# A change to a kernel

A Trainium2 kernel in raw Bass. Each change is traced through the code before it is run; then its result is given, and at the end why.

## The inputs

From the reference program:

~~~python
kernel_name = 'mk_metaformer_d2_conv_nchw512_r2_2c0a2f'
~~~

The reference program's inputs, by name, type and shape:

~~~text
x: float32 [4, 256, 32, 32]
L0_conv_norm_g: float32 [256]
L0_conv_norm_b: float32 [256]
L0_conv_in_proj_w: float32 [256, 64]
L0_conv_conv_w: float32 [128, 4]
L0_conv_conv_b: float32 [128]
L0_conv_x_proj_w: float32 [36, 128]
L0_conv_dt_proj_w: float32 [128, 4]
L0_conv_dt_proj_b: float32 [128]
L0_conv_A_log: float32 [128, 16]
L0_conv_D_param: float32 [128]
L0_conv_out_proj_w: float32 [64, 128]
L0_conv_proj_w: float32 [256, 256]
L0_conv_proj_b: float32 [256]
L0_conv_skip_scale: float32 [1]
L0_ffn_kernel: float32 [256, 256]
L0_ffn_bias: float32 [256]
L0_ffn_input_scale: float32 [1]
L0_ffn_kernel_scale: float32 [1]
L0_ffn_output_grad_scale: float32 [1]
L1_conv_gn_gamma: float32 [256]
L1_conv_gn_beta: float32 [256]
L1_conv_wq: float32 [256, 256]
L1_conv_bq: float32 [256]
L1_conv_wk: float32 [256, 256]
L1_conv_bk: float32 [256]
L1_conv_wv: float32 [256, 256]
L1_conv_bv: float32 [256]
L1_conv_wp: float32 [256, 256]
L1_conv_bp: float32 [256]
L1_ffn_gate_w: float32 [8, 256]
L1_ffn_w1: float32 [8, 1024, 256]
L1_ffn_b1: float32 [8, 1024]
L1_ffn_w2: float32 [8, 256, 1024]
L1_ffn_b2: float32 [8, 256]
~~~

## The kernel

This version passes the check below. Parts that the changes do not touch are left out, as marked.

~~~python
from contextlib import ExitStack
import concourse.bass as bass
from concourse import mybir
F32 = mybir.dt.float32
BF16 = mybir.dt.bfloat16
U32 = mybir.dt.uint32
ALU = mybir.AluOpType
ACT = mybir.ActivationFunctionType
AX_X = mybir.AxisListType.X
P = 128
B, C, L = 4, 256, 1024
CT = C // P
NH = 2
HL = L // NH
NC = 4
DM = C // NC
DI = 128
NS = 16
TAPS = 4
NI = NC * NS
NB = L // P
E = 8
HID = 1024
HB = HID // P
LNS = 5
FP8_MAX = 448.0
# ... lines 27 to 32 stand in the diff
RING = 4
R_DIF, R_CHOSEN, R_ALL = 12, 13, 40
def build_front(nc, t, x3_dram, xm_rows, logits):
    with ExitStack() as ctx:
        def sb(name, shape, dt=F32):
            return ctx.enter_context(nc.sbuf_tensor(f"{name}_sb", shape, dt))
        def sem(name):
            return ctx.enter_context(nc.semaphore(name))
        psum = ctx.enter_context(nc.psum_tensor("psum", [P, 8, 512], F32))
        ident = sb("ident", [P, P])
        mean_w = sb("mean_w", [P, P])
        group_w = sb("group_w", [P, P])
        sel = sb("sel", [P, 2 * NS, P], BF16)
        in_w = sb("in_w", [P, 2, 2 * DI])
        conv_in_w = sb("conv_in_w", [P, 2, TAPS, DI])
        xproj_dt = sb("xproj_dt", [4, DI])
        dtw = sb("dtw", [4, DI])
        dt_w = sb("dt_w", [P, DI])
        bc_w = sb("bc_w", [P, P])
        outp_w = sb("outp_w", [P, DM])
        proj_w = sb("proj_w", [P, CT, C])
        ffn_w = sb("ffn_w", [P, CT, C])
        ffn_q = sb("ffn_q", [P, CT, C], BF16)
        qk_w = sb("qk_w", [P, CT, 2 * C])
        v_w = sb("v_w", [P, CT, C])
        p_w = sb("p_w", [P, CT, C])
        gate_w = sb("gate_w", [P, CT, E])
        qk_b = sb("qk_b", [P, 2 * C])
        cols = sb("cols", [P, 24])
        NG, NBB, PB, FB, GG, GB, BV, BP_ = (cols[:, 2 * i:2 * i + 2] for i in range(8))
        dcols = sb("dcols", [P, 4])
        scal = sb("scal", [P, 8])
        alog = sb("alog", [P, NS])
        a_neg = sb("a_neg", [P, NS])
        fbias_b = sb("fbias_b", [P, CT], BF16)
        fbias = sb("fbias", [P, CT])
# ... lines 69 to 74 stand in the diff
        X = sb("X", [P, CT, L])
        X1 = sb("X1", [P, CT, L])
        X2 = sb("X2", [P, CT, L])
        T = sb("T", [P, CT, L])
        SQ = sb("SQ", [P, CT, L])
        STD = sb("STD", [P, L])
        RSTD = sb("RSTD", [P, L])
        PAD = 4
        XN = sb("XN", [P, CT, PAD + L])
        XC = sb("XC", [P, NC, L])
        SZ = sb("SZ", [P, NC, L])
        DT = sb("DT", [P, NC, L])
        DTX = sb("DTX", [P, NC, L])
        BCS = sb("BCS", [P, NC, L], BF16)
# ... lines 89 to 91 left out
        HC = sb("HC", [P, 2, L])
        YF = sb("YF", [P, L])
        YM = T
        sel_f32 = XC[:, :, :].rearrange("p c l -> p (c l)").rearrange("p (s m) -> p s m", m=P)
# ... lines 96 to 101 stand in the diff
        V = SZ[:, 0:2, :]
        CTXT = SZ[:, 2:4, :]
        XG = DT[:, 0:2, :]
        H5 = DT[:, 2:4, :]
        ATT = DTX[:, 0, 0:2 * C].rearrange("p (a d) -> p a d", a=CT)
        ATTT = DTX[:, 1, 0:2 * C].rearrange("p (a d) -> p a d", a=CT)
# ... lines 108 to 111 left out
        def halves(ap):
            return ap.rearrange("p (h n) -> p h n", h=NH)
        w_loaded = sem("w_loaded")
        prep_dve = sem("prep_dve")
        prep_act = sem("prep_act")
# ... lines 117 to 128 stand in the diff
        pj_ready = sem("pj_ready"); x1_done = sem("x1_done")
        q_step = sem("q_step"); ff_ready = sem("ff_ready"); ff_done = sem("ff_done"); x2_done = sem("x2_done")
        g_sum_ready = sem("g_sum_ready"); g_mean_ready = sem("g_mean_ready"); g_cent = sem("g_cent")
        g_sq_ready = sem("g_sq_ready"); g_var_ready = sem("g_var_ready"); g_std_ready = sem("g_std_ready")
        g_step = sem("g_step"); xg_ready = sem("xg_ready")
        qk_ready = sem("qk_ready"); qk_done = sem("qk_done"); v_ready = sem("v_ready"); v_done = sem("v_done")
        sc_ready = sem("sc_ready"); sm_step = sem("sm_step"); sm_exp = sem("sm_exp"); att_done = sem("att_done")
        at_ready = sem("at_ready"); at_done = sem("at_done"); cx_ready = sem("cx_ready"); cx_done = sem("cx_done")
        po_ready = sem("po_ready"); xh_done = sem("xh_done"); x3_done = sem("x3_done")
        stored = sem("stored")
        tm_ready = sem("tm_ready"); tm_done = sem("tm_done"); gate_ready = sem("gate_ready"); gate_done = sem("gate_done")
        block = ctx.enter_context(nc.Block())
        loads = [
            (ident[:, :], t["c_ident"]), (mean_w[:, :], t["c_mean"]), (group_w[:, :], t["c_group"]),
            (sel_f32, t["c_sel"]), (conv_rep[:, :, :], t["conv_rep"]),
            (xproj_dt[:, :], t["xproj"][0:4, :]), (dtw[:, :], t["dtwT"]),
            (in_w[0:DM, 0, :], t["in_wT"]), (in_w[DM:P, 1, :], t["in_wT"]),
            (bc_w[:, :], t["bc_wT"]), (outp_w[:, :], t["outpT"]),
            (proj_w[:, :, :], t["projT"]), (ffn_w[:, :, :], t["ffn_k"]),
            (qk_w[:, :, 0:C], t["wqT"]), (qk_w[:, :, C:2 * C], t["wkT"]), (v_w[:, :, :], t["wvT"]),
            (p_w[:, :, :], t["wpT"]), (gate_w[:, :, :], t["gateT"]), (qk_b[:, :], t["qk_b"]),
            (cols[:, 0:16], t["cols"]), (dcols[:, 0:3], t["dcols"]), (scal[:, 0:3], t["scal"]),
# ... lines 151 to 153 left out
        @block.sync
        def _(sp):
            for dst, src in loads:
                sp.dma_start(dst, src).then_inc(w_loaded, 16)
# ... lines 158 to 164 stand in the diff
                sp.wait_ge(x1_done, b * 4)
                sp.dma_start(X[:, :, :], t["x"][b]).then_inc(x_loaded, 16)
                store(b - 1)
            store(B - 1)
            sp.wait_ge(stored, B * 32)
        @block.tensor
        def _(pe):
            def mm(o, lhsT, rhs, start, stop, **k):
                return nc.tensor.matmul(o, lhsT, rhs, start=start, stop=stop, **k)
# ... lines 174 to 191 stand in the diff
                        for c in range(CT):
                            i = mm(psum[:, bank(2 * o + h), :], w[:, c, o * P:(o + 1) * P],
                                   src[:, c, h * HL:(h + 1) * HL], c == 0, c == CT - 1)
                        i.then_inc(done, 1)
            pe.wait_ge(w_loaded, W_ALL)
            mm(psum[:, 0, 0:DI], xproj_dt[:, :], dtw[:, :], True, True).then_inc(prep_pe, 1)
            pe.wait_ge(prep_dve, PREP_DVE)
            with pe.Fori(0, B) as b:
# ... lines 200 to 234 stand in the diff
                    for h in range(NH):
                        m = mm(psum[:, h, :], sel[:, s, :], BCS[:, c, h * HL:(h + 1) * HL], True, True)
                    m.then_inc(brep_ready, 1)
                def c_rows(c, s, i, first=False):
                    if not first:
                        pe.wait_ge(hc_ready, i)
                    for h in range(NH):
                        m = mm(psum[:, 2 + h, :], sel[:, NS + s, :], BCS[:, c, h * HL:(h + 1) * HL], True, True)
                    m.then_inc(crep_ready, 1)
                def sum_states(slot, i, first, last):
                    pe.wait_ge(hc_ready, i + 1)
                    for h in range(NH):
                        m = mm(psum[:, 4 + h, :], ident[:, :], HC[:, slot, h * HL:(h + 1) * HL], first, last,
                               skip_group_check=True)
                    m.then_inc(ysum_done, 1)
                def out_proj(c):
                    pe.wait_ge(yf_ready, b * NC + c + 1)
                    if c:
                        pe.wait_ge(ym_done, b * NC + c)
# ... lines 254 to 260 left out
                for c in range(NC):
# ... lines 262 to 268 left out
                    if c:
                        pe.wait_ge(y_read, b * NC + c)
# ... lines 271 to 285 left out
                pe.wait_ge(ym_done, b * NC + NC)
# ... lines 287 to 296 left out
                mm(psum[:, 6, 0:2], group_w[:, :], g_sum, True, True).then_inc(g_mean_ready, 1)
                pe.wait_ge(g_sq_ready, b * 2 + 2)
                mm(psum[:, 7, 0:2], group_w[:, :], g_sq, True, True).then_inc(g_var_ready, 1)
                pe.wait_ge(xg_ready, b * 2 + 2)
                for n in range(NB):
                    if n >= 4:
                        pe.wait_ge(qk_done, b * NB + n - 3)
# ... lines 304 to 314 left out
                pe.wait_ge(qk_done, b * NB + NB)
                for a in range(CT):
                    for n in range(NB):
                        i = mm(psum[:, a, 0:C], QKT[:, n, a * P:(a + 1) * P], QKT[:, n, C:2 * C], n == 0, n == NB - 1)
                    i.then_inc(sc_ready, 1)
                pe.wait_ge(att_done, b * 2 + 2)
                for a in range(CT):
                    for d in range(CT):
                        i = nc.tensor.transpose(psum[:, 2, (2 * d + a) * P:(2 * d + a + 1) * P],
                                                ATT[:, a, d * P:(d + 1) * P], ident[:, :])
# ... lines 325 to 327 left out
                for a in range(CT):
                    for h in range(NH):
                        u = 2 * a + h
                        for d in range(CT):
                            i = mm(psum[:, (3 + u) % 6, :], ATTT[:, d, a * P:(a + 1) * P], V[:, d, h * HL:(h + 1) * HL],
                                   d == 0, d == CT - 1)
                        i.then_inc(cx_ready, 1)
                pe.wait_ge(cx_done, b * 4 + 4)
# ... lines 336 to 342 stand in the diff
                                                T[:, c, n * P:(n + 1) * P], ident[:, :])
                    if n % 4 == 3:
                        i.then_inc(tm_ready, 1)
                for n in range(NB):
                    for c in range(CT):
# ... lines 348 to 354 stand in the diff
            def layer_norm(k, b, eps, var_scale=1.0):
                n = (b * LNS + k) * 2
                for h in range(NH):
                    s = slice(h * HL, (h + 1) * HL)
# ... lines 359 to 370 stand in the diff
            act.wait_ge(w_loaded, W_ALL)
# ... lines 372 to 402 stand in the diff
                    def decay(s, d, free):
                        if free is not None:
                            act.wait_ge(h_ready, free)
                        nc.scalar.activation(DA[:, d, :], DT[:, c, :], ACT.Exp,
                                             scale=a_neg[:, bass.ds(s, 1)]).then_inc(da_ready, 1)
                    decay(0, 0, i - 1 if c else None)
                    decay(1, 1, i if c else None)
# ... lines 410 to 424 stand in the diff
                                         accum_out=g_sq[:, c:c + 1]).then_inc(g_sq_ready, 1)
                act.wait_ge(g_var_ready, b + 1)
                nc.scalar.activation(g_std, psum[:, 7, 0:2], ACT.Sqrt, bias=eps5[:, :]).then_inc(g_std_ready, 1)
                for u in range(4):
                    o, h = u // 2, u % 2
                    act.wait_ge(v_ready, b * 4 + u + 1)
                    nc.scalar.activation(V[:, o, h * HL:(h + 1) * HL], psum[:, 4 + u % 2, :], ACT.Identity,
                                         bias=BV[:, o:o + 1]).then_inc(v_done, 1)
                act.wait_ge(sm_step, b * 3 + 2)
                for a in range(CT):
                    nc.scalar.activation(ATT[:, a, :], psum[:, a, 0:C], ACT.Exp, scale=float(C) ** -0.5,
                                         bias=s_neg[:, a:a + 1], accum_out=s_sum[:, a:a + 1]).then_inc(sm_exp, 1)
                act.wait_ge(at_ready, b + 1)
                nc.scalar.activation(ATTT[:, :, :], psum[:, 2, :].rearrange("p (a d) -> p a d", a=CT),
                                     ACT.Copy).then_inc(at_done, 1)
                for u in range(4):
# ... lines 441 to 451 stand in the diff
            v = nc.vector
            def layer_norm(k, b, src, dst):
                n = (b * LNS + k) * 2
                for h in range(NH):
                    s = slice(h * HL, (h + 1) * HL)
                    dve.wait_ge(ln_mean, n + h + 1)
                    v.tensor_tensor(T[:, :, s], src[:, :, s],
# ... lines 459 to 469 stand in the diff
                steps[0] += 1
                i.then_inc(prep_dve, 1)
                dve.wait_ge(prep_dve, steps[0])
            def round_fp8(val, mag, dst, inv_scale, done):
                done(v.tensor_scalar(val, val, inv_scale, FP8_MAX, ALU.mult, ALU.min))
                done(v.tensor_scalar(val, val, -FP8_MAX, None, ALU.max))
                done(v.tensor_scalar(mag.bitcast(U32), val.bitcast(U32), 0x7F800000, None, ALU.bitwise_and))
                done(v.tensor_scalar(mag, mag, FP8_MIN_NORMAL, ROUND_AT, ALU.max, ALU.mult))
                done(v.tensor_tensor(val, val, mag, ALU.add))
                done(v.tensor_tensor(dst, val, mag, ALU.subtract))
            def log1p(n, e, relu, dst):
                lo, r, hi = RSTD[:, :], H[:, 0, :], H[:, 1, :]
                done = [0]
                def step(i):
                    done[0] += 1
                    i.then_inc(sp_step, 1)
                    dve.wait_ge(sp_step, n * SP_STEPS + done[0])
                step(v.scalar_tensor_tensor(lo, e, LOG_SERIES, e, ALU.is_lt, ALU.mult))
                step(v.tensor_scalar(r, lo, -1.0 / 4, None, ALU.mult))
                step(v.scalar_tensor_tensor(r, r, 1.0 / 3, lo, ALU.add, ALU.mult))
                step(v.scalar_tensor_tensor(r, r, -1.0 / 2, lo, ALU.add, ALU.mult))
                step(v.scalar_tensor_tensor(r, r, 1.0, lo, ALU.add, ALU.mult))
                dve.wait_ge(sp_ln, n + 1)
                step(v.scalar_tensor_tensor(hi, e, LOG_SERIES, STD[:, :], ALU.is_ge, ALU.mult))
                step(v.tensor_tensor(r, r, hi, ALU.add))
                v.tensor_tensor(dst, relu, r, ALU.add).then_inc(dt_done, 1)
# ... lines 496 to 501 stand in the diff
            for par in range(2):
                lo = DM * (1 - par)
                prep(v.memset(in_w[lo:lo + DM, par, :], 0.0))
            for par in range(2):
                prep(v.tensor_tensor(conv_in_w[:, par, :, :], in_w[:, par, 0:DI].unsqueeze(1).broadcast_to((P, TAPS, DI)),
                                     conv_rep[:, :, :], ALU.mult))
            dve.wait_ge(prep_pe, 1)
            prep(v.tensor_copy(dt_w[:, :], psum[:, 0, 0:DI]))
            dve.wait_ge(prep_act, 1)
            prep(v.tensor_scalar(a_neg[:, :], a_neg[:, :], -1.0, None, ALU.mult))
            prep(v.reciprocal(scal[:, 3:5], scal[:, 1:3]))
            prep(v.tensor_tensor(scal[:, 5:6], scal[:, 1:2], scal[:, 2:3], ALU.mult))
            prep(v.tensor_copy(fbias_b[:, :], FB))
            prep(v.tensor_copy(fbias[:, :], fbias_b[:, :]))
            fw = SQ[:, 0, 0:CT * C].rearrange("p (c o) -> p c o", c=CT)
            round_fp8(ffn_w[:, :, :], fw, ffn_q[:, :, :], scal[:, 4:5], prep)
            assert steps[0] == PREP_DVE
            with dve.Fori(0, B) as b:
                dve.wait_ge(x_loaded, b * 16 + 16)
# ... lines 521 to 546 stand in the diff
                        dve.wait_ge(h_ready, i - 1)
                    dve.wait_ge(brep_ready, i + 1)
                    v.tensor_tensor(halves(DBX[:, slot, :]), brep, halves(DTX[:, c, :]), ALU.mult).then_inc(dbx_ready, 1)
                def scan(slot, i, again=True):
# ... lines 551 to 554 left out
                    v.tensor_tensor_scan(H[:, slot, :], DA[:, slot, :], DBX[:, slot, :], 0.0, ALU.mult,
                                         ALU.add).then_inc(h_ready, 1)
                def read_out(slot, i):
                    dve.wait_ge(h_ready, i + 1)
                    dve.wait_ge(crep_ready, i + 1)
                    v.tensor_tensor(halves(HC[:, slot, :]), crep, halves(H[:, slot, :]), ALU.mult).then_inc(hc_ready, 1)
                def gate(c):
                    n = b * NC + c
# ... lines 563 to 565 left out
                    v.scalar_tensor_tensor(halves(YF[:, :]), halves(XC[:, c, :]), dcols[:, 2:3], ysum, ALU.mult,
                                           ALU.add).then_inc(y_read, 1)
                    dve.wait_ge(y_read, n + 1)
                    v.tensor_tensor(YF[:, :], YF[:, :], SZ[:, c, :], ALU.mult).then_inc(yf_ready, 1)
                def skip(c):
                    dve.wait_ge(op_ready, b * NC + c + 1)
                    p0 = DM * (c % 2)
                    v.scalar_tensor_tensor(halves(YM[p0:p0 + DM, c // 2, :]), halves(xn[p0:p0 + DM, c // 2, :]),
                                           scal[p0:p0 + DM, 0:1], psum[p0:p0 + DM, 6:8, :], ALU.mult,
                                           ALU.add).then_inc(ym_done, 1)
                drive(0, 0, b0, again=False)
                for c in range(NC):
# ... lines 578 to 595 left out
                    if c + 1 < NC:
# ... lines 597 to 602 left out
                gate(NC - 1)
                skip(NC - 1)
                dve.wait_ge(ym_done, b * NC + NC)
                layer_norm(1, b, YM, T)
                for u in range(4):
                    o, h = u // 2, u % 2
                    s = slice(h * HL, (h + 1) * HL)
                    dve.wait_ge(pj_ready, b * 4 + u + 1)
                    v.scalar_tensor_tensor(X1[:, o, s], psum[:, u, :], PB[:, o:o + 1], X[:, o, s], ALU.add,
# ... lines 612 to 618 stand in the diff
                    i.then_inc(q_step, 1)
                    dve.wait_ge(q_step, b * 6 + qs[0])
                round_fp8(T[:, :, :], SQ[:, :, :], QB, scal[:, 3:4], q_done)
                dve.wait_ge(ff_done, b * 4 + 4)
# ... lines 623 to 629 stand in the diff
                v.tensor_copy(g_mean, psum[:, 6, 0:2]).then_inc(g_step, 1)
                dve.wait_ge(g_step, b * 3 + 1)
                for c in range(CT):
                    v.tensor_scalar(XG[:, c, :], H5[:, c, :], g_mean[:, c:c + 1], None, ALU.subtract).then_inc(g_cent, 1)
                dve.wait_ge(g_std_ready, b + 1)
                v.reciprocal(g_rs, g_std).then_inc(g_step, 1)
                dve.wait_ge(g_step, b * 3 + 2)
                v.tensor_tensor(g_sc, g_rs, GG, ALU.mult).then_inc(g_step, 1)
                dve.wait_ge(g_step, b * 3 + 3)
                for c in range(CT):
                    v.tensor_scalar(XG[:, c, :], XG[:, c, :], g_sc[:, c:c + 1], GB[:, c:c + 1], ALU.mult,
                                    ALU.add).then_inc(xg_ready, 1)
                for n in range(NB):
                    dve.wait_ge(qk_ready, b * NB + n + 1)
                    v.tensor_tensor(QKT[:, n, :], psum[:, n % 4, :], qk_b[:, :], ALU.add).then_inc(qk_done, 1)
                dve.wait_ge(sc_ready, b * 2 + 2)
                v.tensor_reduce(s_max, psum[:, 0:2, 0:C], AX_X, ALU.max).then_inc(sm_step, 1)
                dve.wait_ge(sm_step, b * 3 + 1)
                v.tensor_scalar(s_neg, s_max, -(float(C) ** -0.5), None, ALU.mult).then_inc(sm_step, 1)
                dve.wait_ge(sm_exp, b * 2 + 2)
                v.reciprocal(s_rec, s_sum).then_inc(sm_step, 1)
                dve.wait_ge(sm_step, b * 3 + 3)
                for a in range(CT):
                    v.tensor_scalar(ATT[:, a, :], ATT[:, a, :], s_rec[:, a:a + 1], None, ALU.mult).then_inc(att_done, 1)
                dve.wait_ge(xh_done, b + 1)
                for u in range(4):
                    o, h = u // 2, u % 2
                    s = slice(h * HL, (h + 1) * HL)
                    dve.wait_ge(po_ready, b * 4 + u + 1)
                    v.scalar_tensor_tensor(X2[:, o, s], psum[:, u, :], BP_[:, o:o + 1], X2[:, o, s], ALU.add,
                                           ALU.add).then_inc(x3_done, 1)
# ... lines 661 to 668 stand in the diff
    import numpy as np
    f = {k: np.asarray(v) for k, v in inp.items()}
    a = {}
    def by_tile(w):
        return np.ascontiguousarray(w.reshape(w.shape[0] // P, P, w.shape[1]).transpose(1, 0, 2))
    def cols(v):
        return v.reshape(-1, P).T
    c = "L0_conv_"
    a["x"] = np.ascontiguousarray(f["x"].reshape(B, CT, P, L).transpose(0, 2, 1, 3))
    a["conv_rep"] = np.ascontiguousarray(np.broadcast_to(f[c + "conv_w"].T, (P, TAPS, DI)))
    a["xproj"] = f[c + "x_proj_w"]
    a["dtwT"] = np.ascontiguousarray(f[c + "dt_proj_w"].T)
    a["in_wT"] = np.ascontiguousarray(f[c + "in_proj_w"].T)
    a["bc_wT"] = np.ascontiguousarray(np.tile(f[c + "x_proj_w"][4:36], (4, 1)).T)
    a["outpT"] = np.ascontiguousarray(f[c + "out_proj_w"].T)
    a["projT"] = by_tile(f[c + "proj_w"].T)
# ... lines 685 to 717 left out
def build_moe(nc, t, x3_dram, xm_rows, y_rows, logits, out):
    with ExitStack() as ctx:
        def sb(name, shape, dt=F32):
            return ctx.enter_context(nc.sbuf_tensor(f"{name}_sb", shape, dt))
        def sem(name):
            return ctx.enter_context(nc.semaphore(name))
        psum = ctx.enter_context(nc.psum_tensor("psum_moe", [P, 8, 512], F32))
        ident = sb("m_ident", [P, P])
# ... lines 726 to 732 left out
        before = sb("before", [P, P])
# ... lines 734 to 762 left out
        c_loaded = sem("c_loaded"); w_loaded = sem("w_loaded"); x3_loaded = [sem(f"x3_loaded{k}") for k in range(2)]
        route = sem("route"); route_exp = sem("route_exp"); rank_ready = sem("rank_ready")
        onehot_ready = sem("onehot_ready"); onehot_used = sem("onehot_used"); onehot_hi = sem("onehot_hi"); tab_done = sem("tab_done")
        ix_ready = sem("ix_ready"); indices_there = sem("indices_there")
        xg_ready = [sem(f"xg_ready{k}") for k in range(RING)]
        t1_ready = sem("t1_ready"); xgt_done = sem("xgt_done"); m1_ready = sem("m1_ready"); hg_done = sem("hg_done")
        t2_ready = sem("t2_ready"); gelu_done = sem("gelu_done"); m2_ready = sem("m2_ready"); y_copied = sem("y_copied")
        y_stored = [sem(f"y_stored{k}") for k in range(2)]
        iy_ready = sem("iy_ready"); yg_ready = [sem(f"yg_ready{k}") for k in range(2)]
        o_half = sem("o_half"); o_ready = sem("o_ready"); ot_ready = sem("ot_ready"); o_done = sem("o_done")
        out_stored = sem("out_stored")
# ... lines 774 to 779 left out
        def _(sp):
            for d, s in consts:
                sp.dma_start(d, s).then_inc(c_loaded, 16)
            for e in range(E):
                sp.dma_start(W1[:, e, :, :], t["w1T"][e]).then_inc(w_loaded, 16)
                sp.dma_start(W2[:, e, :, :], t["w2T"][e]).then_inc(w_loaded, 16)
            rows = y_rows.rearrange("(t p) c -> t p c", p=P)
            with sp.Fori(0, NT // 2) as i:
                for k in range(2):
                    sp.wait_ge(y_copied, i * 2 + k + 1)
                    sp.dma_start(rows[i * 2 + k], YS[:, k, :]).then_inc(y_stored[k], 16)
            for k in range(2):
                sp.dma_start(X3[:, k, :, :], x3_dram[k]).then_inc(x3_loaded[k], 16)
            for b in range(B):
                sp.wait_ge(o_done, b * NB + NB)
                sp.dma_start(out[b], X3[:, b % 2, :, :]).then_inc(out_stored, 16)
                if b + 2 < B:
                    sp.wait_ge(out_stored, b * 16 + 16)
                    sp.dma_start(X3[:, b % 2, :, :], x3_dram[b + 2]).then_inc(x3_loaded[b % 2], 16)
            sp.wait_ge(out_stored, B * 16)
        @block.gpsimd
        def _(pool):
            def gather(tile, k):
                nc.gpsimd.tensor_copy(IX[:, k:k + 1], TAB[:, bass.ds(tile, 1)]).then_inc(ix_ready, 1)
                pool.wait_ge(ix_ready, tile + 1)
                pool.sem_inc(indices_there, 1)
                pool.indirect_dma_start(XG[:, k, :], None, xm_rows,
                                        bass.IndirectOffsetOnAxis(ap=IX[:, k:k + 1], axis=0)).then_inc(xg_ready[k], 16)
# ... lines 808 to 816 left out
            def gather_results(n, k):
                for j in range(2):
                    nc.gpsimd.tensor_copy(IY[:, k, j:j + 1], SLOT[:, j, bass.ds(n, 1)]).then_inc(iy_ready, 1)
                pool.wait_ge(iy_ready, n * 2 + 2)
                pool.sem_inc(indices_there, 1)
                for j, y in enumerate((Y1, Y2)):
                    pool.indirect_dma_start(y[:, k, :], None, y_rows,
                                            bass.IndirectOffsetOnAxis(ap=IY[:, k, j:j + 1], axis=0)).then_inc(yg_ready[k], 16)
# ... lines 825 to 831 left out
        def _(pe):
            def mm(o, lhsT, rhs, start, stop, **k):
                return nc.tensor.matmul(o, lhsT, rhs, start=start, stop=stop, **k)
# ... lines 835 to 838 left out
            mm(psum[:, 1, 0:NG_ * E], ones[:, :], flat, True, True).then_inc(rank_ready, 1)
# ... lines 840 to 876 left out
            pe.wait_ge(w_loaded, 2 * E * 16)
# ... lines 878 to 906 left out
        def _(act):
            act.wait_ge(c_loaded, C_ALL)
            act.wait_ge(route, R_DIF)
            nc.scalar.activation(EX[:, :], DIF[:, :], ACT.Exp).then_inc(route_exp, 1)
            act.wait_ge(route, R_ALL)
            def tile_out(tile, k, free):
                e = act.value_load(TE[0:1, bass.ds(tile, 1)], min_val=0, max_val=E - 1)
                act.wait_ge(t2_ready, tile + 1)
                for j in range(HB):
                    m = nc.scalar.activation(HGT[:, j, :], psum[:, 2 + j // 4, (j % 4) * P:(j % 4 + 1) * P], ACT.Gelu,
                                             bias=b1[:, bass.ds(e, 1), j])
# ... lines 918 to 921 left out
                nc.scalar.activation(YS[:, k, :], psum[:, 4, 0:C], ACT.Copy).then_inc(y_copied, 1)
# ... lines 923 to 928 left out
        def _(dve):
# ... lines 930 to 986 left out
            for g in range(8):
# ... lines 988 to 990 left out
                v.tensor_tensor(OLO[:, g % 2, :, :], iota_p[:, :].unsqueeze(1).broadcast_to((P, 8, P)),
                                lo[:, s].unsqueeze(2).broadcast_to((P, 8, P)), ALU.is_equal).then_inc(onehot_ready, 1)
                v.tensor_tensor(OHI[:, g % 2, :, :], iota_p[:, 0:NT].unsqueeze(1).broadcast_to((P, 8, NT)),
                                hi[:, s].unsqueeze(2).broadcast_to((P, 8, NT)), ALU.is_equal).then_inc(onehot_hi, 1)
                dve.wait_ge(onehot_hi, g + 1)
                tok = token[:, 8 * (g % 4):8 * (g % 4) + 8].unsqueeze(2).broadcast_to((P, 8, NT))
                v.tensor_tensor(OHI[:, g % 2, :, :], OHI[:, g % 2, :, :], tok, ALU.mult).then_inc(onehot_ready, 1)
            dve.wait_ge(onehot_used, 8)
            v.tensor_copy(TAB[:, :], psum[:, 2, 0:NT]).then_inc(tab_done, 1)
            def rows_turned(tile, k2):
                dve.wait_ge(t1_ready, tile + 1)
                v.tensor_copy(XGT[:, k2, :, :].rearrange("p c m -> p (c m)"), psum[:, 6, 0:C]).then_inc(xgt_done, 1)
            def hidden(tile):
                dve.wait_ge(m1_ready, tile + 1)
                v.tensor_copy(HG.rearrange("p (h n) -> p h n", h=NH), psum[:, 0:2, :]).then_inc(hg_done, 1)
# ... lines 1006 to 1016 left out
            with dve.Fori(0, B // 2) as bb:
                for b2_ in range(2):
                    for n in range(NB):
                        k = n % 2
                        g = bb * (2 * NB) + (b2_ * NB + n)
                        dve.wait_ge(yg_ready[k], bb * (2 * NB * 16) + (b2_ * NB + n - k + 2) * 16)
                        v.tensor_scalar(O[:, k, :], Y1[:, k, :], P1[:, bass.ds(g, 1)], None, ALU.mult).then_inc(o_half, 1)
                        dve.wait_ge(o_half, g + 1)
                        v.scalar_tensor_tensor(O[:, k, :], Y2[:, k, :], P2[:, bass.ds(g, 1)], O[:, k, :], ALU.mult,
                                               ALU.add).then_inc(o_ready, 1)
# ... lines 1027 to 1030 left out
                        v.tensor_tensor(x, psum[:, 5 + 2 * k, 0:C].rearrange("p (c m) -> p c m", c=CT), x,
                                        ALU.add).then_inc(o_done, 1)
def kernel(**inputs):
# ... lines 1034 to 1043 left out
    with nc.sbuf_tensor("logits_sb", [P, NG_, E], F32) as logits:
# ... lines 1045 to 1049 left out
~~~

## The check

Each version is built for the chip and then run in the instruction-level simulator with its race detector on. The run must end, and the outputs must be finite and agree with the reference within bounds. A version can fail by a data race, a semaphore race, a deadlock, NaN or inf, wrong values, a read of memory that it has not written, or a refusal by the build. The simulator fills memory that was never written with NaN and refuses most reads of bytes that still belong to an earlier tile.

## Change 1, to the kernel above

~~~diff
--- before.py
+++ after.py
@@ -27,6 +27,7 @@
 FP8_MIN_NORMAL = 2.0 ** -6
 LOG_SERIES = 1.0 / 64
 SP_STEPS = 7
+INV_POW = 1.0 / C ** 2
 ROUND_AT = 1.5 * 2.0 ** 20
 NG_ = B * NB
 NT = 2 * B * L // P + E
@@ -69,6 +70,11 @@
         eps6 = sb("eps6", [P, 1])
         eps65 = sb("eps65", [P, 1])
         eps5 = sb("eps5", [P, 1])
+        eps6_n = sb("eps6_n", [P, 1])
+        eps65_n = sb("eps65_n", [P, 1])
+        eps5_n = sb("eps5_n", [P, 1])
+        std_t = sb("std_t", [P, NB])
+        rstd_t = sb("rstd_t", [P, NB])
         small = sb("small", [P, 32])
         g_sum, g_mean, g_sq, g_std, g_rs, g_sc = (small[:, 2 * i:2 * i + 2] for i in range(6))
         s_max, s_neg, s_sum, s_rec = (small[:, 12 + 2 * i:14 + 2 * i] for i in range(4))
@@ -96,6 +102,7 @@
         conv_rep = SQ[:, 1, 0:TAPS * DI].rearrange("p (k d) -> p k d", k=TAPS)
         xn = XN[:, :, PAD:]
         R1 = YF
+        DIAG = STD
         QB = DA[:, :, :].rearrange("p a l -> p (a l)").bitcast(BF16)[:, 0:CT * L].rearrange("p (c l) -> p c l", c=CT)
         QKT = XC[:, :, :].rearrange("p c l -> p (c l)").rearrange("p (n q) -> p n q", n=NB)
         TM = XC[:, 0:2, :].rearrange("p c l -> p (c l)").rearrange("p (n q) -> p n q", n=NB)
@@ -117,12 +124,12 @@
         prep_pe = sem("prep_pe")
         x_loaded = sem("x_loaded")
         ln_mean = sem("ln_mean"); ln_cent = sem("ln_cent"); ln_sq = sem("ln_sq"); ln_var = sem("ln_var")
-        ln_std = sem("ln_std"); ln_rstd = sem("ln_rstd"); ln_done = sem("ln_done")
+        ln_std = sem("ln_std"); ln_rstd = sem("ln_rstd"); ln_diag = sem("ln_diag"); ln_rep = sem("ln_rep"); ln_done = sem("ln_done")
         aff_done = sem("aff_done")
-        inp_ready = sem("inp_ready"); silu_done = sem("silu_done")
+        xi_ready = sem("xi_ready"); xc_done = sem("xc_done"); z_ready = sem("z_ready"); sz_done = sem("sz_done")
         dtp_ready = sem("dtp_ready"); bcp_ready = sem("bcp_ready")
         sp_abs = sem("sp_abs"); sp_exp = sem("sp_exp"); sp_ln = sem("sp_ln"); sp_relu = sem("sp_relu"); sp_step = sem("sp_step")
-        dt_done = sem("dt_done"); dtx_done = sem("dtx_done"); bc_split = sem("bc_split")
+        dt_done = sem("dt_done"); dtx_done = sem("dtx_done"); bc_copy = sem("bc_copy"); bc_split = sem("bc_split")
         brep_ready = sem("brep_ready"); dbx_ready = sem("dbx_ready"); da_ready = sem("da_ready")
         h_ready = sem("h_ready"); crep_ready = sem("crep_ready"); hc_ready = sem("hc_ready"); ysum_done = sem("ysum_done")
         y_read = sem("y_read"); yf_ready = sem("yf_ready"); op_ready = sem("op_ready"); ym_done = sem("ym_done")
@@ -158,7 +165,7 @@
             def store(b):
                 sp.wait_ge(x3_done, (b + 1) * 4)
                 sp.dma_start(x3_dram[b], X2[:, :, :]).then_inc(stored, 16)
-                sp.wait_ge(tm_done, (b + 1) * 2)
+                sp.wait_ge(tm_done, (b + 1) * NB)
                 sp.dma_start(xm_rows.rearrange("(b n p) c -> b p n c", n=NB, p=P)[b], TM).then_inc(stored, 16)
             sp.dma_start(X[:, :, :], t["x"][0]).then_inc(x_loaded, 16)
             with sp.Fori(1, B) as b:
@@ -174,18 +181,27 @@
             def layer_norm(k, b, src):
                 n = (b * LNS + k) * 2
                 if k:
-                    pe.wait_ge(ln_std, n)
+                    pe.wait_ge(ln_done, (b * (LNS - 1) + k) * NH)
                 for h in range(NH):
                     s = slice(h * HL, (h + 1) * HL)
                     for c in range(CT):
                         i = mm(psum[:, 6 + h, :], mean_w[:, :], src[:, c, s], c == 0, c == CT - 1)
                     i.then_inc(ln_mean, 1)
                 for h in range(NH):
-                    s = slice(h * HL, (h + 1) * HL)
                     pe.wait_ge(ln_sq, n + h + 1)
-                    for c in range(CT):
-                        i = mm(psum[:, 6 + h, :], mean_w[:, :], SQ[:, c, s], c == 0, c == CT - 1)
+                    if h == 0:
+                        pe.wait_ge(ln_cent, n + 1)
+                    for j in range(NB // NH):
+                        m = h * (NB // NH) + j
+                        for c in range(CT):
+                            i = mm(psum[:, 6 + h, m:m + 1], SQ[:, c, m * P:(m + 1) * P], mean_w[:, 0:1],
+                                   c == 0, c == CT - 1)
                     i.then_inc(ln_var, 1)
+                if k == LNS - 1:
+                    return
+                for h in range(NH):
+                    pe.wait_ge(ln_diag, (b * (LNS - 1) + k) * NH + h + 1)
+                    mm(psum[:, 6 + h, :], mean_w[:, :], DIAG[:, h * HL:(h + 1) * HL], True, True).then_inc(ln_rep, 1)
             def linear(w, src, bank, done):
                 for o in range(CT):
                     for h in range(NH):
@@ -200,35 +216,36 @@
                 pe.wait_ge(x_loaded, b * 16 + 16)
                 layer_norm(0, b, X)
                 pe.wait_ge(aff_done, b * 4 + 2)
-                for u in range(16):
-                    c, kind, h = u // 4, (u // 2) % 2, u % 2
-                    if u >= 6:
-                        pe.wait_ge(silu_done, b * 16 + u - 5)
-                    if kind == 0:
+                def conv_proj(c):
+                    for h in range(NH):
                         for k in range(TAPS):
                             o = PAD - TAPS + 1 + k + h * HL
-                            i = mm(psum[:, u % 6, :], conv_in_w[:, c % 2, k, :], XN[:, c // 2, o:o + HL],
+                            i = mm(psum[:, 2 * (c % 2) + h, :], conv_in_w[:, c % 2, k, :], XN[:, c // 2, o:o + HL],
                                    k == 0, k == TAPS - 1)
-                    else:
-                        i = mm(psum[:, u % 6, :], in_w[:, c % 2, DI:2 * DI],
-                               XN[:, c // 2, PAD + h * HL:PAD + (h + 1) * HL], True, True)
-                    i.then_inc(inp_ready, 1)
-                pe.wait_ge(silu_done, b * 16 + 16)
+                        i.then_inc(xi_ready, 1)
+                conv_proj(0)
+                conv_proj(1)
                 for c in range(NC):
-                    if c >= 2:
-                        pe.wait_ge(sp_abs, b * NC + c - 1)
-                        pe.wait_ge(sp_relu, b * NC + c - 1)
-                    for h in range(NH):
-                        i = mm(psum[:, 2 * (c % 2) + h, :], dt_w[:, :], XC[:, c, h * HL:(h + 1) * HL], True, True)
+                    pe.wait_ge(xc_done, (b * NC + c) * NH + NH)
+                    if c:
+                        pe.wait_ge(sp_relu, b * NC + c)
+                    for h in range(NH):
+                        i = mm(psum[:, 4 + h, :], dt_w[:, :], XC[:, c, h * HL:(h + 1) * HL], True, True)
                     i.then_inc(dtp_ready, 1)
-                    if c >= 1:
-                        pe.wait_ge(bc_split, (b * NC + c - 1) * 4 + 2)
-                    for h in range(NH):
-                        i = mm(psum[:, 4 + h, :], bc_w[:, :], XC[:, c, h * HL:(h + 1) * HL], True, True)
+                    if c:
+                        pe.wait_ge(bc_split, (b * NC + c - 1) * 3 + 1)
+                    for h in range(NH):
+                        i = mm(psum[:, 6 + h, :], bc_w[:, :], XC[:, c, h * HL:(h + 1) * HL], True, True)
                     i.then_inc(bcp_ready, 1)
-                pe.wait_ge(bc_split, b * 4 * NC + 4 * NC)
+                    for h in range(NH):
+                        mm(psum[:, 2 * (c % 2) + h, :], in_w[:, c % 2, DI:2 * DI],
+                           XN[:, c // 2, PAD + h * HL:PAD + (h + 1) * HL], True, True).then_inc(z_ready, 1)
+                    if c + 2 < NC:
+                        pe.wait_ge(sz_done, (b * NC + c) * NH + NH)
+                        conv_proj(c + 2)
+                pe.wait_ge(sz_done, (b + 1) * NC * NH)
+                pe.wait_ge(bc_split, (b + 1) * NC * 3)
                 pe.wait_ge(sp_relu, b * NC + NC)
-                pe.wait_ge(sp_abs, b * NC + NC)
                 def b_rows(c, s, i, first=False):
                     if not first:
                         pe.wait_ge(dbx_ready, i)
@@ -336,7 +353,6 @@
                 linear(p_w, CTXT, lambda u: u, po_ready)
                 pe.wait_ge(x3_done, b * 4 + 4)
                 layer_norm(4, b, X2)
-                pe.wait_ge(ln_done, b * 2 * LNS + 2 * LNS)
                 for n in range(NB):
                     for c in range(CT):
                         i = nc.tensor.transpose(psum[:, n // 2, (n % 2) * C + c * P:(n % 2) * C + (c + 1) * P],
@@ -348,7 +364,7 @@
                         i = mm(psum[:, 4, n * E:(n + 1) * E], T[:, c, n * P:(n + 1) * P], gate_w[:, c, :],
                                c == 0, c == CT - 1)
                 i.then_inc(gate_ready, 1)
-                pe.wait_ge(tm_done, b * 2 + 2)
+                pe.wait_ge(tm_done, b * NB + NB)
                 pe.wait_ge(gate_done, b + 1)
         @block.scalar
         def _(act):
@@ -359,12 +375,12 @@
                     act.wait_ge(ln_cent, n + h + 1)
                     nc.scalar.activation(SQ[:, :, s], T[:, :, s], ACT.Square).then_inc(ln_sq, 1)
                 for h in range(NH):
-                    s = slice(h * HL, (h + 1) * HL)
+                    m = slice(h * (NB // NH), (h + 1) * (NB // NH))
                     act.wait_ge(ln_var, n + h + 1)
-                    nc.scalar.activation(STD[:, s], psum[:, 6 + h, :], ACT.Sqrt, bias=eps[:, :],
+                    nc.scalar.activation(std_t[:, m], psum[:, 6 + h, m], ACT.Sqrt, bias=eps[:, :],
                                          scale=var_scale).then_inc(ln_std, 1)
             def affine(k, b):
-                act.wait_ge(ln_done, (b * LNS + k) * 2 + 2)
+                act.wait_ge(ln_done, (b * (LNS - 1) + k) * NH + 2)
                 for c in range(CT):
                     nc.scalar.activation(xn[:, c, :], T[:, c, :], ACT.Identity, scale=NG[:, c:c + 1],
                                          bias=NBB[:, c:c + 1]).then_inc(aff_done, 1)
@@ -372,31 +388,38 @@
             nc.scalar.activation(a_neg[:, :], alog[:, :], ACT.Exp).then_inc(prep_act, 1)
             act.wait_ge(prep_dve, PREP_DVE)
             with act.Fori(0, B) as b:
-                layer_norm(0, b, eps65, 1.0 + 1e-5)
+                layer_norm(0, b, eps65_n, (1.0 + 1e-5) * INV_POW)
                 affine(0, b)
-                for u in range(16):
-                    c, kind, h = u // 4, (u // 2) % 2, u % 2
-                    act.wait_ge(inp_ready, b * 16 + u + 1)
-                    if kind == 0:
-                        i = nc.scalar.activation(XC[:, c, h * HL:(h + 1) * HL], psum[:, u % 6, :], ACT.Silu,
-                                                 bias=dcols[:, 0:1])
-                    else:
-                        i = nc.scalar.activation(SZ[:, c, h * HL:(h + 1) * HL], psum[:, u % 6, :], ACT.Silu)
-                    i.then_inc(silu_done, 1)
+                def silu_x(c):
+                    for h in range(NH):
+                        act.wait_ge(xi_ready, (b * NC + c) * NH + h + 1)
+                        nc.scalar.activation(XC[:, c, h * HL:(h + 1) * HL], psum[:, 2 * (c % 2) + h, :], ACT.Silu,
+                                             bias=dcols[:, 0:1]).then_inc(xc_done, 1)
+                silu_x(0)
+                silu_x(1)
                 for c in range(NC):
                     n = b * NC + c
-                    tmp = T[:, c % 2, :]
+                    e = T[:, c % 2, :]
+                    act.wait_ge(bcp_ready, n + 1)
+                    nc.scalar.activation(halves(BCS[:, c, :]), psum[:, 6:8, :], ACT.Copy).then_inc(bc_copy, 1)
                     act.wait_ge(dtp_ready, n + 1)
                     if c >= 2:
                         act.wait_ge(dt_done, n - 1)
-                    nc.scalar.activation(halves(tmp), psum[:, 2 * (c % 2):2 * (c % 2) + 2, :], ACT.Abs,
-                                         bias=dcols[:, 1:2]).then_inc(sp_abs, 1)
+                    nc.scalar.activation(halves(e), psum[:, 4:6, :], ACT.Abs, bias=dcols[:, 1:2]).then_inc(sp_abs, 1)
+                    nc.scalar.activation(halves(SQ[:, c % 2, :]), psum[:, 4:6, :], ACT.Relu,
+                                         bias=dcols[:, 1:2]).then_inc(sp_relu, 1)
                     act.wait_ge(sp_abs, n + 1)
-                    nc.scalar.activation(tmp, tmp, ACT.Exp, scale=-1.0).then_inc(sp_exp, 1)
+                    nc.scalar.activation(e, e, ACT.Exp, scale=-1.0).then_inc(sp_exp, 1)
                     act.wait_ge(sp_exp, n + 1)
                     if c:
                         act.wait_ge(sp_step, (n - 1) * SP_STEPS + 6)
-                    nc.scalar.activation(STD[:, :], tmp, ACT.Ln, bias=1.0).then_inc(sp_ln, 1)
+                    nc.scalar.activation(STD[:, :], e, ACT.Ln, bias=1.0).then_inc(sp_ln, 1)
+                    for h in range(NH):
+                        act.wait_ge(z_ready, n * NH + h + 1)
+                        nc.scalar.activation(SZ[:, c, h * HL:(h + 1) * HL], psum[:, 2 * (c % 2) + h, :],
+                                             ACT.Silu).then_inc(sz_done, 1)
+                    if c + 2 < NC:
+                        silu_x(c + 2)
                 for c in range(NC):
                     act.wait_ge(dt_done, b * NC + c + 1)
                     i = b * NI + c * NS
@@ -410,15 +433,15 @@
                     with act.Fori(2, NS - 1, 2) as s:
                         decay(s, 0, i + s - 1)
                         decay(s + 1, 1, i + s)
-                layer_norm(1, b, eps5)
+                layer_norm(1, b, eps5_n, INV_POW)
                 affine(1, b)
-                layer_norm(2, b, eps5)
+                layer_norm(2, b, eps5_n, INV_POW)
                 for u in range(4):
                     o, h = u // 2, u % 2
                     act.wait_ge(ff_ready, b * 4 + u + 1)
                     nc.scalar.activation(SQ[:, o, h * HL:(h + 1) * HL], psum[:, u, :], ACT.Identity,
                                          scale=scal[:, 5:6], bias=fbias[:, o:o + 1]).then_inc(ff_done, 1)
-                layer_norm(3, b, eps6)
+                layer_norm(3, b, eps6_n, INV_POW)
                 act.wait_ge(g_cent, b * 2 + 2)
                 for c in range(CT):
                     nc.scalar.activation(SQ[:, c, :], XG[:, c, :], ACT.Square,
@@ -441,11 +464,12 @@
                     act.wait_ge(cx_ready, b * 4 + u + 1)
                     nc.scalar.activation(CTXT[:, u // 2, (u % 2) * HL:(u % 2 + 1) * HL], psum[:, (3 + u) % 6, :],
                                          ACT.Copy).then_inc(cx_done, 1)
-                layer_norm(4, b, eps5)
-                for k in range(2):
-                    act.wait_ge(tm_ready, b * 2 + k + 1)
-                    nc.scalar.activation(TM[:, 4 * k:4 * k + 4, :].rearrange("p (a n) c -> p a (n c)", a=2),
-                                         psum[:, 2 * k:2 * k + 2, :], ACT.Copy).then_inc(tm_done, 1)
+                layer_norm(4, b, eps5, 1.0)
+                act.wait_ge(ln_rstd, (b + 1) * LNS * NH)
+                for n in range(NB):
+                    act.wait_ge(tm_ready, b * 2 + n // 4 + 1)
+                    nc.scalar.activation(TM[:, n, :], psum[:, n // 2, (n % 2) * C:(n % 2 + 1) * C], ACT.Identity,
+                                         scale=rstd_t[:, n:n + 1]).then_inc(tm_done, 1)
                 act.wait_ge(stored, b * 32 + 32)
         @block.vector
         def _(dve):
@@ -459,11 +483,22 @@
                                     psum[:, 6 + h, :].unsqueeze(1).broadcast_to((P, CT, HL)),
                                     ALU.subtract).then_inc(ln_cent, 1)
                 for h in range(NH):
+                    m = slice(h * (NB // NH), (h + 1) * (NB // NH))
+                    dve.wait_ge(ln_std, n + h + 1)
+                    v.reciprocal(rstd_t[:, m], std_t[:, m]).then_inc(ln_rstd, 1)
+                    if k < LNS - 1:
+                        dve.wait_ge(ln_rstd, n + h + 1)
+                        v.tensor_tensor(DIAG[:, h * HL:(h + 1) * HL].rearrange("p (n q) -> p n q", q=P),
+                                        ident[:, :].unsqueeze(1).broadcast_to((P, NB // NH, P)),
+                                        rstd_t[:, m].unsqueeze(2).broadcast_to((P, NB // NH, P)),
+                                        ALU.mult).then_inc(ln_diag, 1)
+                if k == LNS - 1:
+                    return
+                for h in range(NH):
                     s = slice(h * HL, (h + 1) * HL)
-                    dve.wait_ge(ln_std, n + h + 1)
-                    v.reciprocal(RSTD[:, s], STD[:, s]).then_inc(ln_rstd, 1)
-                    dve.wait_ge(ln_rstd, n + h + 1)
-                    v.tensor_tensor(dst[:, :, s], T[:, :, s], RSTD[:, s].unsqueeze(1).broadcast_to((P, CT, HL)),
+                    dve.wait_ge(ln_rep, (b * (LNS - 1) + k) * NH + h + 1)
+                    v.tensor_tensor(dst[:, :, s], T[:, :, s],
+                                    psum[:, 6 + h, :].unsqueeze(1).broadcast_to((P, CT, HL)),
                                     ALU.mult).then_inc(ln_done, 1)
             steps = [0]
             def prep(i):
@@ -496,6 +531,9 @@
             v.memset(eps6[:, :], 1e-6)
             v.memset(eps65[:, :], 1e-11)
             v.memset(eps5[:, :], 1e-5)
+            v.memset(eps6_n[:, :], 1e-6 * INV_POW)
+            v.memset(eps65_n[:, :], 1e-11 * INV_POW)
+            v.memset(eps5_n[:, :], 1e-5 * INV_POW)
             prep(v.memset(XN[:, :, 0:PAD], 0.0))
             dve.wait_ge(w_loaded, W_ALL)
             prep(v.tensor_copy(sel[:, :, :], sel_f32))
@@ -521,26 +559,20 @@
                 layer_norm(0, b, X, T)
                 for c in range(NC):
                     n = b * NC + c
-                    relu = SQ[:, c % 2, :]
-                    dve.wait_ge(sp_abs, n + 1)
-                    v.tensor_scalar(halves(relu), psum[:, 2 * (c % 2):2 * (c % 2) + 2, :], dcols[:, 1:2], 0.0,
-                                    ALU.add, ALU.max).then_inc(sp_relu, 1)
-                    dve.wait_ge(bcp_ready, n + 1)
-                    v.tensor_copy(halves(BCS[:, c, :]), psum[:, 4:6, :]).then_inc(bc_split, 1)
-                    dve.wait_ge(bc_split, n * 4 + 1)
-                    v.tensor_tensor(halves(R1[64:128, :]), psum[64:128, 4:6, :], halves(BCS[64:128, c, :]),
+                    dve.wait_ge(bc_copy, n + 1)
+                    v.tensor_tensor(halves(R1[64:128, :]), psum[64:128, 6:8, :], halves(BCS[64:128, c, :]),
                                     ALU.subtract).then_inc(bc_split, 1)
-                    dve.wait_ge(bc_split, n * 4 + 2)
+                    dve.wait_ge(bc_split, n * 3 + 1)
                     v.tensor_copy(BCS[64:128, c, :], R1[64:128, :]).then_inc(bc_split, 1)
-                    dve.wait_ge(bc_split, n * 4 + 3)
+                    dve.wait_ge(bc_split, n * 3 + 2)
                     v.tensor_tensor(BCS[96:128, c, :], R1[96:128, :], BCS[96:128, c, :],
                                     ALU.subtract).then_inc(bc_split, 1)
                     dve.wait_ge(sp_exp, n + 1)
-                    log1p(n, T[:, c % 2, :], relu, DT[:, c, :])
+                    log1p(n, T[:, c % 2, :], SQ[:, c % 2, :], DT[:, c, :])
                     dve.wait_ge(dt_done, n + 1)
                     v.tensor_tensor(DTX[:, c, :], DT[:, c, :], XC[:, c, :], ALU.mult).then_inc(dtx_done, 1)
                 dve.wait_ge(dtx_done, b * NC + NC)
-                dve.wait_ge(bc_split, b * 4 * NC + 4 * NC)
+                dve.wait_ge(bc_split, (b + 1) * NC * 3)
                 b0 = b * NI
                 def drive(c, slot, i, again=True):
                     if again:
@@ -612,7 +644,7 @@
                                            ALU.add).then_inc(x1_done, 1)
                 dve.wait_ge(x1_done, b * 4 + 4)
                 layer_norm(2, b, X1, T)
-                dve.wait_ge(ln_done, b * 2 * LNS + 6)
+                dve.wait_ge(ln_done, b * NH * (LNS - 1) + 6)
                 qs = [0]
                 def q_done(i):
                     qs[0] += 1
@@ -623,7 +655,7 @@
                 v.tensor_tensor(X2[:, :, :], X1[:, :, :], SQ[:, :, :], ALU.add).then_inc(x2_done, 1)
                 dve.wait_ge(x2_done, b + 1)
                 layer_norm(3, b, X2, H5)
-                dve.wait_ge(ln_done, b * 2 * LNS + 8)
+                dve.wait_ge(ln_done, b * NH * (LNS - 1) + 8)
                 v.tensor_reduce(g_sum, H5, AX_X, ALU.add).then_inc(g_sum_ready, 1)
                 v.tensor_tensor(X2[:, :, :], X2[:, :, :], H5, ALU.add).then_inc(xh_done, 1)
                 dve.wait_ge(g_mean_ready, b + 1)
@@ -661,8 +693,10 @@
                 dve.wait_ge(x3_done, b * 4 + 4)
                 layer_norm(4, b, X2, T)
                 dve.wait_ge(gate_ready, b + 1)
-                v.tensor_copy(logits[:, bass.ds(b * NB, NB), :],
-                              psum[:, 4, 0:NB * E].rearrange("p (n e) -> p n e", n=NB)).then_inc(gate_done, 1)
+                dve.wait_ge(ln_rstd, (b + 1) * LNS * NH)
+                v.tensor_tensor(logits[:, bass.ds(b * NB, NB), :],
+                                psum[:, 4, 0:NB * E].rearrange("p (n e) -> p n e", n=NB),
+                                rstd_t[:, :].unsqueeze(2).broadcast_to((P, NB, E)), ALU.mult).then_inc(gate_done, 1)
                 dve.wait_ge(stored, b * 32 + 32)
 PREP_DVE = 1 + 1 + 2 + 2 + 1 + 1 + 1 + 1 + 1 + 1 + 6
 def lay_out(inp):
~~~

### Trace

1. The diff, hunk by hunk.
 - `INV_POW` = 1/65536.
 - Five small SBUF tensors are added: three eps columns, `std_t` and `rstd_t`, both [128, 8].
 - `DIAG = STD`.
 - Semaphores `ln_diag`, `ln_rep`, `xi_ready`, `xc_done`, `z_ready`, `sz_done` and `bc_copy` replace `inp_ready` and `silu_done`.
 - The store waits `tm_done` at 8 per batch.
 - PE layer norm: variance goes to single columns of banks 6/7, followed by a replication matmul.
 - PE projections: conv and z in banks 0-3, dt in 4/5, bc in 6/7.
 - PE tail: the `ln_done` wait is dropped and `tm_done` becomes 8 per batch.
 - ACT: sqrt to `std_t`, a new softplus order, relu and BCS copy moved here, per-tile TM scaling.
 - DVE: reciprocal, diagonal, multiply from PSUM; `bc_split` at 3 per c; scaled logits.
 - The added tensors hold 76 bytes per partition.

2. Is the norm arithmetic right? `mm(psum[:, 6 + h, m:m + 1], SQ[:, c, m * P:(m + 1) * P], mean_w[:, 0:1]...)` gives out[q, 0] = sum over p of SQ[p, mP+q]·mean. That is the variance of token q of tile m, provided `c_mean` holds 1/C; its values are not printed, but the old mean used it that way. `std_t` = sqrt(var/C² + eps/C²) = std/C, and the reciprocal is C/std. DIAG[p, n, q] = ident[p, q]·C/std. `mean_w` against it gives 1/std on every partition. For k = 4, `eps5` with scale 1.0 gives plain 1/std, with no replication. The arithmetic agrees.

3. Columns and accumulate bits: h=0 writes columns 0-3 of bank 6, and h=1 columns 4-7 of bank 7. ACT reads `psum[:, 6 + h, m]` with m = 0:4, then 4:8. Each column is a two-matmul group that closes before the next starts. The Trainium skill's PSUM page says a starting matmul clears bits of the whole bank, not data, so finished columns survive. An output of [128, 1] from fp32 operands is legal.

4. Who still reads bank 6/7 when PE overwrites it? The mean of half h is read by DVE for `ln_cent`; ACT squares after `ln_cent`; PE waits `ln_sq, n + h + 1`. That orders the variance after the mean read. The replication waits `ln_diag`, which follows the reciprocal, which follows `ln_std`, so ACT has finished reading the columns. DVE reads the copy after `ln_rep`. The next norm begins with `pe.wait_ge(ln_done, (b * (LNS - 1) + k) * NH)`: b=0, k=1 gives 2; k=4 gives 8; b=3, k=4 gives 32. DVE increments twice for each of k=0..3, so 8 per batch. All meet.

5. Does the norm deadlock? DVE issues cent0, cent1, recip0, diag0, recip1, diag1, mult0, mult1. PE issues var0, var1, rep0, rep1. ACT issues sq0, sq1, std0, std1. Each wait points to an instruction reachable without the waiter, so the chain runs out.

6. STD doubles as DIAG and as the softplus log. After norm 0, PE's read of DIAG precedes `ln_rep`, then `ln_done`, then ACT's affine, which comes before Ln writes STD. Before norm 1, DVE's log1p has passed `sp_ln` and step 6, the last read of STD, before DIAG is written. Between norms DVE has waited both `ln_rep` counts. No overlap is left.

7. `std_t` and `rstd_t` across norms: ACT rewrites `std_t` for k+1 only after `ln_var` of k+1, which PE reaches after `ln_done` of k. After k=4 ACT itself waits `ln_rstd, (b + 1) * LNS * NH`: 10 for b=0, 40 for b=3, against two reciprocals per norm and five norms. `rstd_t` is read by ACT for TM; DVE waits `stored` before the next batch, and that store follows `tm_done`. The logits read is DVE's own, behind the same `ln_rstd` count.

8. Projections, b=0. PE waits `aff_done` 2 and issues conv 0 (banks 0, 1) and conv 1 (banks 2, 3). ACT's silu raises `xc_done` to 4.
 - c=0: PE waits `xc_done` 2, dt to 4/5, bc to 6/7, z to 0/1 (silu_x(0) has drained them), then waits `sz_done` 2.
 - ACT: waits `bcp_ready` 1, copies BCS, then Abs, Relu, Exp, Ln, and z silu at `z_ready` 1 and 2. `sz_done` becomes 2, PE issues conv 2, and ACT's silu_x(2) follows.
 - c=1: PE waits `sp_relu` 1 and `bc_split` 1; both come from c=0 work that needs no c=1 matmul.
 - c=3: `xc_done` 8, `sp_relu` 3, `bc_split` 7; no conv follows. Final waits: `sz_done` 8, `bc_split` 12, `sp_relu` 4. They match 2, 3 and 1 increments per c.
 For b=3 the last counts are 32, 48 and 16, again exact. No cycle appears.

9. With `sp_abs` gone from PE, can dt matmuls overrun the Abs read of banks 4/5? Abs precedes Relu on ACT, whose queue the PSUM page calls strict FIFO; Relu reads the same banks and PE waits its `sp_relu`. The Exp behind Relu also waits `sp_abs`. Is the Relu output in SQ visible to DVE? Log1p waits `sp_exp`, then `sp_ln`, both incremented by ACT instructions issued after Relu, with waits between them and long work before the final add reads SQ. This leans on in-order completion on ACT; the added code gives no direct wait on `sp_relu` in DVE.

10. Reuse of T and SQ halves: at c=2, `act.wait_ge(dt_done, n - 1)` is 1, the add that consumed c=0's e and relu. At c=3 it is 2. For c=0 and 1 SQ's last readers are norm 0's variance matmuls, which ACT passed at `ln_var`. STD's reuse at c>0 waits `(n - 1) * SP_STEPS + 6`, the step that reads it.

11. BCS: DVE subtracts after `bc_copy` n+1, so ACT and DVE do not meet in banks 6/7. `bc_split` runs to n·3+1, +2, +3; its two inner waits match. PE rewrites 6/7 for c at `(c - 1) * 3 + 1`, after that subtract, which itself follows the copy.

12. SZ and XC lost `silu_done`. DVE's DTX reads XC after `bc_copy`, which chains from `bcp_ready` and `xc_done`. Gate reads SZ after `brep_ready`, sent after PE's wait for all `sz_done`.

13. Tail: T keeps centred values for k=4. The transposes need `ln_cent`, reached through both `ln_sq` waits. Tile n is turned so tokens lie on partitions, so `rstd_t[:, n:n + 1]` is the right scale, and logits use tile n for columns n·E. `tm_ready` 1 serves n 0-3 in banks 0/1 while PE writes banks 2/3, then 2 serves the rest. `tm_done` is 8, matching the store's `(b + 1) * NB` and PE's wait. Bank 4 is read by DVE after `gate_ready`.

14. Operands: every DVE addition has at most one PSUM input, and the two SBUF inputs of DIAG start at partition 0. The eps memsets precede a DVE increment of `prep_dve` that ACT awaits.

15. Weighing: no count, bank or buffer is left unordered on the printed lines. The riskiest new access is DVE's read of ACT's relu in SQ, closed by `dve.wait_ge(sp_exp, n + 1)` behind ACT's FIFO. The forecast is a pass; what remains is same-engine completion order and lines not printed.

Verdict before the run: it passes the check (chance of passing: 88 in 100).

### Result

The version passed the check.

## Why change 1 passed

A near version failed with a semaphore race:

~~~text
SemaphoreRace: Activation (I-1129) increments semaphore 128:bc_split from 4 to 5 and is not ordered after DVE (I-1575)'s wait for it >= 3, which can be met by DVE (I-1571) (incremented it to 3) and also by this update: on hardware the wait may pass after either.
~~~

From that version to this one (the hunks that bear on the fault; 3 others are left out):

~~~diff
--- before.py
+++ after.py
@@ -234,5 +234,5 @@
                     i.then_inc(dtp_ready, 1)
                     if c:
-                        pe.wait_ge(bc_split, (b * NC + c - 1) * 4 + 2)
+                        pe.wait_ge(bc_split, (b * NC + c - 1) * 3 + 1)
                     for h in range(NH):
                         i = mm(psum[:, 6 + h, :], bc_w[:, :], XC[:, c, h * HL:(h + 1) * HL], True, True)
@@ -402,5 +402,5 @@
                     e = T[:, c % 2, :]
                     act.wait_ge(bcp_ready, n + 1)
-                    nc.scalar.activation(halves(BCS[:, c, :]), psum[:, 6:8, :], ACT.Copy).then_inc(bc_split, 1)
+                    nc.scalar.activation(halves(BCS[:, c, :]), psum[:, 6:8, :], ACT.Copy).then_inc(bc_copy, 1)
                     act.wait_ge(dtp_ready, n + 1)
                     if c >= 2:
@@ -560,10 +560,10 @@
                 for c in range(NC):
                     n = b * NC + c
-                    dve.wait_ge(bc_split, n * 4 + 1)
+                    dve.wait_ge(bc_copy, n + 1)
                     v.tensor_tensor(halves(R1[64:128, :]), psum[64:128, 6:8, :], halves(BCS[64:128, c, :]),
                                     ALU.subtract).then_inc(bc_split, 1)
-                    dve.wait_ge(bc_split, n * 4 + 2)
+                    dve.wait_ge(bc_split, n * 3 + 1)
                     v.tensor_copy(BCS[64:128, c, :], R1[64:128, :]).then_inc(bc_split, 1)
-                    dve.wait_ge(bc_split, n * 4 + 3)
+                    dve.wait_ge(bc_split, n * 3 + 2)
                     v.tensor_tensor(BCS[96:128, c, :], R1[96:128, :], BCS[96:128, c, :],
                                     ALU.subtract).then_inc(bc_split, 1)
~~~

The place most easily broken is the BCS copy, which the change moves to ACT. Its completion must release DVE's first subtract without disturbing DVE's own count. The version keeps two counters. `psum[:, 6:8, :], ACT.Copy).then_inc(bc_copy, 1)` counts only ACT, and `dve.wait_ge(bc_copy, n + 1)` reads it. `bc_split` then has one incrementing engine, DVE, three times per `c`, so `n * 3 + 1` and `n * 3 + 2` can be met only by DVE's own steps.

In the near version the copy incremented `bc_split`. With n = 0, ACT makes it 1 and DVE makes it 2, 3 and 4. PE's wait `(b * NC + c - 1) * 4 + 2` passes at 2, which frees the matmuls of c = 1, so ACT's next copy may finish while DVE still sits at `bc_split, n * 4 + 3`. That is the message's pair: Activation's increment "from 4 to 5" against DVE's wait for >= 3, which DVE's I-1571 should meet.

The message gives the rule: a wait must not be able to pass on an increment that it did not count and that is ordered neither after the wait nor after the increments that it counted. In the kernel before the change all four `bc_split` increments came from DVE, which protected the same waits.

The trace in hindsight. The forecast was right. Steps 8 and 11 carried it: 7 at c = 3, 12 per batch and 48 at the end recount correctly, and the subtract does follow `bc_copy`. Step 11 tested the counts and the order of accesses to banks 6/7; it did not ask which engines increment `bc_split`, the point on which the near version failed.

Step 9's doubt, that DVE has no direct `sp_relu` wait before reading SQ, is settled for the checker by the pass. On a chip it is not run and rests on ACT's in-order queue. Step 2 took the values in `c_mean` from earlier use, since they are not printed.

To carry over. When a change moves one increment of a shared semaphore to another engine, recount the values and also ask whether the moved increment for the next round can meet a wait of this round. Here an earlier release on the same count allowed exactly that, and a separate semaphore removed it.
